# A change to a kernel

A Trainium2 kernel in raw Bass. Each change is traced through the code before it is run; then its result is given, and at the end why.

## The kernel

This version passes the check below. Parts that the changes do not touch are left out, as marked.

~~~python
from contextlib import ExitStack
import concourse.bass as bass
from concourse import mybir
P = 128
F32 = mybir.dt.float32
I32 = mybir.dt.int32
BF16 = mybir.dt.bfloat16
U32 = mybir.dt.uint32
ALU = mybir.AluOpType
ACT = mybir.ActivationFunctionType
AX = mybir.AxisListType
ONE_TAG = 0x40000000
DST_BITS = 13
# ... lines 14 to 19 stand in the diff
    E = src.shape[0]
    H, D, _ = W_heads.shape
    HD = H * D
    HID = W1.shape[1]
    NE = Wg.shape[1]
    NT = -(-N // P)
    LASTP = N - (NT - 1) * P
    KF = C // P
    KH = HD // P
    HR = HD + H
    HR2 = C + 4
    MC = HID // P
    EP = 125
    EC = E // EP
    SC = 1024
    PC = SC - EC
    FB = SC.bit_length() - 1
    GT = 2
    UG = 8
    NG = -(-((E + NT * (GT * P - 1)) // (GT * P)) // UG) * UG
    NTL = NG * GT
    US = UG * GT
    HV = H - 3
    SURPLUS = ((NT * P + P - 1) << DST_BITS) | PAD_DST | ONE_TAG
    assert EP * EC == E and P * PC >= NT * (GT * P - 1) and NTL <= SC and N <= NT * P < PAD_DST
# ... lines 45 to 47 left out
    BT = 4
    NB1 = -(-NT // BT)
    NB2 = -(-((N + NE * (P - 1)) // P) // BT)
    TT = NB2 * BT
    T_SURPLUS = (NE << DST_BITS) | PAD_DST | ONE_TAG
    assert P * TPC >= NE * (P - 1) and TT <= TC and NB2 % 2 == 0 and NB1 % 2 == 1
    XR = 2 * C + 2
    with ExitStack() as ctx:
        def sb(name, shape, dt=F32):
            return ctx.enter_context(nc.sbuf_tensor(name, shape, dt))
        def ps(name, shape, dt=F32):
            return ctx.enter_context(nc.psum_tensor(name, shape, dt))
        def sem(name):
            return ctx.enter_context(nc.semaphore(name))
        h1_dram = nc.dram_tensor("h1_rows", (NT * P, HR), F32, kind="Internal").ap()
        h2_dram = nc.dram_tensor("h2_rows", (NT * P, HR2), F32, kind="Internal").ap()
        tok_dram = nc.dram_tensor("token_rows", (NT * P, XR), F32, kind="Internal").ap()
        order_dram = nc.dram_tensor("token_order", (P * TC,), F32, kind="Internal").ap()
        WD0 = (NT + 1) * C
        arena = sb("arena", [P, max((NT + 1) * HD, WD0 + NE * MC * C)])
        xn = arena[:, 0:NT * C].rearrange("p (t f) -> p t f", t=NT)
        wraw = arena[:, NT * C:NT * C + KH * C].rearrange("p (c f) -> p c f", c=KH)
        wo0 = NT * C + KH * C
        woraw = arena[:, wo0:wo0 + KF * HD].rearrange("p (m f) -> p m f", m=KF)
        wd_sb = arena[:, WD0:WD0 + NE * MC * C]
        work = sb("work", [P, US * HR])
# ... lines 74 to 80 stand in the diff
        padwini = work[:, 3 * EC + 3 * PC:3 * EC + 4 * PC].bitcast(I32)
        def ring(n, width, depth=2):
# ... lines 83 to 102 stand in the diff
        iota = sb("iota", [P, P])
        iotai = work[:, 3 * EC + 4 * PC:3 * EC + 4 * PC + P].bitcast(I32)
        ones = sb("ones", [P, P])
        wT = sb("wT", [P, KF, HD + 2 * H])
        amat = sb("amat", [P, KH, 2 * H])
# ... lines 108 to 113 stand in the diff
        gcol = sb("gcol", [P, KH])
        becol = sb("becol", [P, KH])
        goutb, beoutb = wT[:, 0, 0:C], wT[:, 1, 0:C]
        stats = sb("stats", [P, NT, 6])
        mean = sb("mean", [P, NT])
        var = sb("var", [P, NT])
        rstd = sb("rstd", [P, NT])
        tmp = sb("tmp", [P, NT])
        xnT = work[:, 8 * HD:9 * HD].rearrange("p (s k q) -> p s k q", s=2, k=KF)
        hrow = ring(11 * HD, HR)
        hraw = ring(11 * HD + 2 * HR, HR)
        bias1 = work[:, 9 * HD:9 * HD + HR]
        bias_s = sb("bias_s", [P, H])
        s_tab = sb("s_tab", [P, (NT + 1) * H])
        s_tab2 = sb("s_tab2", [P, NT + 1])
        keys = [sb("keys_a", [P, SC]), sb("keys_b", [P, SC])]
        var1, rstd1 = (keys[0][:, n * NT * H:(n + 1) * NT * H] for n in range(2))
        mean1, tmp1 = (keys[1][:, n * NT * H:(n + 1) * NT * H] for n in range(2))
        xT = [k[:, :].rearrange("p (k q) -> p k q", k=KF) for k in keys]
        cnt = sb("cnt", [P, NT])
        tot = sb("tot", [P, NT + 1])
        toti = sb("toti", [P, NT], I32)
        padf = sb("padf", [P, NT])
        padcum = sb("padcum", [P, NT])
        zeros = sb("zeros", [P, NT])
        sgn = sb("sgn", [P, 1])
        sgni = sb("sgni", [P, 1], I32)
        dst_idx = sb("dst_idx", [P, NTL], I32)
        src_lo = sb("src_lo", [P, NTL])
        win_i = sb("win_i", [P, NG], I32)
        win_pe = sb("win_pe", [P, NG // 4], I32)
        win_dve = sb("win_dve", [P, NG // 4], I32)
        staged = sb("staged", [P, 2, US // 2], I32)
# ... lines 147 to 149 left out
        s_rest = keys[0][:, 0:2 * (NT + 1) * H].rearrange("p (a n) -> p a n", a=2)
# ... lines 151 to 153 left out
        scaled = sb("scaled", [P, 2 * GT * HD])
        scaled1 = scaled[:, :].rearrange("p (s u f) -> p s u f", s=2, u=GT)
        scaled2 = scaled[:, 0:2 * GT * P].rearrange("p (s u f) -> p s u f", s=2, u=GT)
        w1_sb = scaled[:, :].rearrange("p (k f) -> p k f", k=KF)
        assert 2 * GT * HD == KF * HID
        b1c = sb("b1c", [P, MC])
        wg_sb = sb("wg_sb", [P, MC, NE])
        bg_sb = sb("bg_sb", [NE, 1])
# ... lines 162 to 167 stand in the diff
        picki = sb("picki", [P, NT], I32)
        tpadno = sb("tpadno", [P, TPC], I32)
        tpadnof = sb("tpadnof", [P, TPC])
# ... lines 171 to 176 stand in the diff
        st_from = sb("st_from", [P, 2, BT], I32)
        st_to = sb("st_to", [P, 2, BT], I32)
        orow = arena[:, 0:2 * BT * C].rearrange("p (s c) -> p s c", s=2 * BT)
        bd_sb = arena[0:1, 2 * BT * C:(2 * BT + NE) * C]
        big = ps("big", [P, 4, 512])
        tps = ps("tps", [P, 2, 512])
# ... lines 183 to 193 left out
        class Agg:
            def __init__(self, n):
                self.staged = sem(f"idx_staged{n}")
                self.got = [sem(f"got{n}_{c}") for c in range(US)]
# ... lines 198 to 206 left out
                self.mm = sem(f"agg_mm{n}")
                self.added = sem(f"added{n}")
        agg = [Agg(1), Agg(2)]
        sums, centred = sem("sums"), sem("centred")
        x1_scaled, x1t_mm, elu_act, elu_u, h2_mm, h2_ready = (sem("x1_scaled"), sem("x1t_mm"), sem("elu_act"),
# ... lines 212 to 218 stand in the diff
        xn2_ready, xn2T_mm, xn2T_ready = sem("xn2_ready"), sem("xn2T_mm"), sem("xn2T_ready")
        up_mm, up_ready, lg_mm, lg_ready = sem("up_mm"), sem("up_ready"), sem("lg_mm"), sem("lg_ready")
        tok_stored = [sem("tok_stored0"), sem("tok_stored1")]
        lexp_asked, lexp_done, prob_ready, prob_stored = (sem("lexp_asked"), sem("lexp_done"), sem("prob_ready"),
                                                          sem("prob_stored"))
# ... lines 224 to 227 left out
        xt2_mm, xt2_ready, up2_mm, up2_ready = sem("xt2_mm"), sem("xt2_ready"), sem("up2_mm"), sem("up2_ready")
        y_mm, o_ready, sto_done, out_done = sem("y_mm"), sem("o_ready"), sem("sto_done"), sem("out_done")
        def wait(eng, s, n):
            if not (isinstance(n, int) and n <= 0):
                eng.wait_ge(s, n)
        def pool_wait(s, n):
# ... lines 234 to 239 stand in the diff
            step(0, 0)
            step(1, 1)
            m = n // 2
            with eng.Fori(1, m) as i:
                step(2 * i, 0)
                step(2 * i + 1, 1)
            for t in range(2 * m, n + extra):
                step(t, t % 2)
# ... lines 248 to 255 left out
        def cols(t, width):
            return bass.ds(t * width, width)
# ... lines 258 to 273 left out
        gb_in, lgT_ready, lgt_mm = sem("gb_in"), sem("lgT_ready"), sem("lgt_mm")
        pool_gate, s_split = sem("pool_gate"), sem("s_split")
        br2_ready, y_batch, bd_in = sem("br2_ready"), sem("y_batch"), sem("bd_in")
# ... lines 277 to 290 left out
        def _(sp):
            sp.dma_start(srcdst[0:EP, 0, :], src.rearrange("(p c) -> p c", p=EP)).then_inc(edges_in, 16)
            sp.dma_start(srcdst[0:EP, 1, :], dst.rearrange("(p c) -> p c", p=EP)).then_inc(edges_in, 16)
            sp.wait_ge(zero_x, 2)
            sp.dma_start(xn[:, 0:NT - 1, :], x[0:(NT - 1) * P, :].rearrange("(t p) f -> p t f", p=P)).then_inc(x_in, 16)
            sp.dma_start(xn[0:LASTP, NT - 1, :], x[(NT - 1) * P:N, :]).then_inc(x_in, 16)
            sp.dma_start(wraw, W_heads.rearrange("h d f -> (h d) f").rearrange("(c p) f -> p c f", p=P)).then_inc(w_in, 16)
            sp.dma_start(woraw, W_out.rearrange("(m p) f -> p m f", p=P)).then_inc(w_in, 16)
            def column(to, v):
                sp.dma_start(to, v.rearrange("(c p) -> p c", p=P), allow_slow_non_contiguous=True).then_inc(w_in, 16)
# ... lines 301 to 315 left out
            def store1(t, j):
                wait(sp, biased, t + 1)
                sp.dma_start(h1_dram[cols(t, P), :], hrow[:, j, :]).then_inc(h_stored[j], 16)
            steps(sp, NT, 0, store1)
            for to, vec in ((goutb, g_out), (beoutb, beta_out)):
                sp.dma_start(to, vec.rearrange("(o n) -> o n", o=1).broadcast_to([P, C])).then_inc(gb_in, 16)
            def store2(t, j):
                wait(sp, h2_ready, t + 1)
                sp.dma_start(h2_dram[cols(t, P), :], hrow[:, j, 0:HR2]).then_inc(h2_stored[j], 16)
            steps(sp, NT, 0, store2)
            sp.wait_ge(h2_mm, NT)
            for e in range(NE):
                sp.dma_start(wd_sb[:, e * MC * C:(e + 1) * MC * C].rearrange("p (c f) -> p c f", c=MC),
# ... lines 329 to 353 stand in the diff
            sp.wait_ge(order_out, 16)
            sp.dma_start(tord[:, :].bitcast(F32), order_dram.rearrange("(c p) -> p c", p=P),
                         allow_slow_non_contiguous=True).then_inc(order_in, 16)
            sp.wait_ge(out_done, 16 * TT)
        @block.gpsimd
        def _(pool):
# ... lines 360 to 366 left out
            pool.iota(padno, pattern=[[1, PC]], base=0, channel_multiplier=PC).then_inc(consts, 1)
# ... lines 368 to 371 left out
            pool.memset(s_tab[:, NT * H:(NT + 1) * H], 0.0).then_inc(consts, 1)
            pool.memset(s_tab2[:, NT:NT + 1], 0.0).then_inc(consts, 1)
            pool.memset(hrow[:, :, :], 0.0).then_inc(consts, 1)
            def add_bias(t, j):
                pool_wait(h_ready, t + 1)
                if isinstance(t, int):
# ... lines 378 to 380 left out
                pool.tensor_tensor(hrow[:, j, 0:HR], hraw[:, j, :], bias1[:, 0:HR], ALU.add).then_inc(biased, 1)
            pool.wait_ge(bias_ready, 1)
            steps(pool, NT, 0, add_bias)
            def gathers(a, table, rows, width, used):
                def turn(i):
                    for half in range(2):
                        lo = half * (US // 2)
                        first = UG * i + half * (UG // 2)
                        pool_wait(used, first - UG // 2)
                        pool.tensor_copy(staged[:, half, :], dst_idx[:, bass.ds(US * i + lo, US // 2)]).then_inc(a.staged, 1)
                        pool_wait(a.staged, 2 * i + half + 1)
                        for c in range(lo, lo + US // 2):
                            pool.indirect_dma_start(rows[:, c, 0:width], None, table[:, :],
                                                    bass.IndirectOffsetOnAxis(ap=staged[:, half, c - lo:c - lo + 1].bitcast(U32),
# ... lines 395 to 400 left out
            pool.wait_ge(h_stored[1], 16 * (NT // 2))
            gathers(agg[0], h1_dram, got1, HR, agg[0].mm)
            pool.wait_ge(h2_stored[0], 16 * ((NT + 1) // 2))
            pool.wait_ge(h2_stored[1], 16 * (NT // 2))
            gathers(agg[1], h2_dram, got2, HR2, agg[1].mm)
# ... lines 406 to 413 stand in the diff
                    pool_wait(o_ready, BT * (b - 1))
                    pool.tensor_copy(st_from[:, j, :], tok_from[:, bass.ds(BT * b, BT)]).then_inc(st_done, 1)
                    pool_wait(st_done, b + 1)
                    for q in range(BT):
                        c = BT * j + q
                        pool.indirect_dma_start(tok[:, c, :], None, tok_dram[:, :],
                                                bass.IndirectOffsetOnAxis(ap=st_from[:, j, q:q + 1].bitcast(U32), axis=0)
                                                ).then_inc(tok_in[c], 16)
                if is_in(b - 1, NB2):
                    k = 1 - j
                    pool_wait(out_done, 16 * BT * (b - 1))
                    pool.tensor_copy(st_to[:, k, :], tok_to[:, bass.ds(BT * (b - 1), BT)]).then_inc(sto_done, 1)
                    pool_wait(sto_done, b)
                    for q in range(BT):
                        pool_wait(o_ready, BT * (b - 1) + q + 1)
                        pool_wait(out_done, 16 * (BT * (b - 1) + q))
                        pool.indirect_dma_start(out[:, :], bass.IndirectOffsetOnAxis(ap=st_to[:, k, q:q + 1].bitcast(U32), axis=0),
                                                orow[:, BT * k + q, :], None, bounds_check=N - 1, oob_is_err=False
                                                ).then_inc(out_done, 16)
            steps(pool, NB2, 1, tokens)
        @block.vector
        def _(v):
            def done(ins):
                chain[0] += 1
                return ins.then_inc(dve, 1)
            def settle():
                v.wait_ge(dve, chain[0])
            asked = [0]
            def inverse_root(var_, y, t_):
# ... lines 443 to 450 left out
                done(v.tensor_tensor(t_, y, y, ALU.mult))
                settle()
                done(v.tensor_tensor(t_, t_, var_, ALU.mult))
                settle()
                done(v.tensor_scalar(t_, t_, -0.5, 1.5, ALU.mult, ALU.add))
                settle()
                done(v.tensor_tensor(y, y, t_, ALU.mult))
                settle()
            def finish_stats():
                settle()
                done(v.tensor_tensor(mean[:, :], stats[:, :, 1], stats[:, :, 4], ALU.add))
                done(v.tensor_tensor(tmp[:, :], stats[:, :, 1], stats[:, :, 4], ALU.subtract))
                done(v.tensor_tensor(var[:, :], stats[:, :, 2], stats[:, :, 5], ALU.add))
                settle()
                done(v.tensor_scalar(mean[:, :], mean[:, :], 0.5, None, ALU.mult))
                done(v.tensor_tensor(tmp[:, :], tmp[:, :], tmp[:, :], ALU.mult))
                done(v.tensor_scalar(var[:, :], var[:, :], 1.0 / C, LN_EPS, ALU.mult, ALU.add))
                settle()
                done(v.scalar_tensor_tensor(var[:, :], tmp[:, :], 0.25, var[:, :], ALU.mult, ALU.add))
                inverse_root(var[:, :], rstd[:, :], tmp[:, :])
                v.sem_inc(rstd_done, 1)
            v.wait_ge(edges_in, 32)
            v.wait_ge(consts, 10)
            done(v.memset(zeros[:, :], 0.0))
# ... lines 475 to 489 stand in the diff
            v.wait_ge(x_in, 32)
            for t in range(NT):
                done(v.bn_stats(stats[:, t, :], xn[:, t, :]))
            finish_stats()
            for t in range(NT):
                v.tensor_scalar(xn[:, t, :], xn[:, t, :], mean[:, t:t + 1], rstd[:, t:t + 1],
                                ALU.subtract, ALU.mult).then_inc(xn_ready, 1)
            v.wait_ge(wt_mm, 2 * KH + 2)
            v.tensor_tensor(brow2[:, :], brow2[:, :], big[0:1, 3, 0:C + 2], ALU.subtract).then_inc(br2_ready, 1)
            counted = [0]
            def pad_keys(nw, unit, pno, pnof, pwin, pwini, to, tag, step_, offset):
# ... lines 501 to 505 left out
                done(v.tensor_tensor(padf[:, 0:nw], tot[:, 1:nw + 1], tot[:, 0:nw], ALU.subtract))
                settle()
                done(v.tensor_scalar(toti[:, 0:nw], padf[:, 0:nw], float(unit - 1), None, ALU.add))
                settle()
                sh = unit.bit_length() - 1
                done(v.tensor_scalar(toti[:, 0:nw], toti[:, 0:nw], sh, sh, ALU.logical_shift_right, ALU.logical_shift_left))
                settle()
                done(v.tensor_tensor(padf[:, 0:nw], toti[:, 0:nw], padf[:, 0:nw], ALU.subtract))
# ... lines 514 to 516 left out
                done(v.tensor_tensor_scan(padcum[:, 0:nw], padf[:, 0:nw], zeros[:, 0:nw], 0.0, ALU.add, ALU.add))
                for w in range(nw):
                    settle()
                    done(v.scalar_tensor_tensor(pwin, pnof, padcum[:, w:w + 1], pwin, ALU.is_ge, ALU.add))
                settle()
                done(v.tensor_scalar(pwini, pwin, float(step_), float(offset), ALU.mult, ALU.add))
# ... lines 523 to 624 left out
            def split_scores(tab, nh):
# ... lines 626 to 628 left out
                for k in range(3):
                    to = parts[:, :, k, :]
# ... lines 631 to 642 left out
            def aggregate(a, layer):
                nh, width, got, hr = (H, HD, got1, HR) if layer == 0 else (1, C, got2, HR2)
                windows = Windows(v, win_dve, -1)
                def step(g, j):
# ... lines 647 to 655 left out
                    if is_in(g + 2, NG):
# ... lines 657 to 663 left out
                        v.tensor_tensor(score[:, k % 4, :, 0:nh], big[:, 2 + k % 2, 0:GT * nh].rearrange("p (u h) -> p u h", u=GT),
                                        got[:, GT * k:GT * k + GT, width:width + nh], ALU.add).then_inc(a.score, 1)
                        wait(v, a.score, g + 3)
                        v.scalar_tensor_tensor(lrel[:, k % 4, :, 0:nh], score[:, k % 4, :, 0:nh], LEAK, score[:, k % 4, :, 0:nh],
                                               ALU.mult, ALU.max).then_inc(a.lrel, 1)
                    k = (j + 1) % UG
                    if is_in(g + 1, NG):
                        wait(v, a.exp, g + 2)
                        wait(v, a.mm, g)
                        if layer == 0:
                            for u in range(GT):
                                ins = v.tensor_tensor(
# ... lines 676 to 678 left out
                            ins.then_inc(a.scaled, 1)
                        else:
                            v.tensor_tensor(scaled2[:, k % 2, :, :], hot[:, k, :, :],
                                            ew[:, k % 4, :, 0:1].broadcast_to([P, GT, P]), ALU.mult).then_inc(a.scaled, 1)
                    if is_in(g - 1, NG):
# ... lines 684 to 686 left out
                        to = arena[:, bass.ds(w * width, width)]
                        v.tensor_tensor(to, to, big[:, (j + 1) % 2, 0:width], ALU.add).then_inc(a.added, 1)
# ... lines 689 to 691 left out
            def head_stats(t, j):
                for h in range(H):
                    ins = v.bn_stats(hstats[:, (t * H + h) * 6:(t * H + h + 1) * 6], arena[:, t * HD + h * D:t * HD + (h + 1) * D])
                ins.then_inc(sums, 1)
# ... lines 696 to 700 left out
            done(v.tensor_tensor(tmp1, hs[:, :, 1], hs[:, :, 4], ALU.subtract))
            done(v.tensor_tensor(var1, hs[:, :, 2], hs[:, :, 5], ALU.add))
            settle()
            done(v.tensor_scalar(mean1, mean1, 0.5, None, ALU.mult))
            done(v.tensor_tensor(tmp1, tmp1, tmp1, ALU.mult))
            done(v.tensor_scalar(var1, var1, 1.0 / D, LN_EPS, ALU.mult, ALU.add))
            settle()
            done(v.scalar_tensor_tensor(var1, tmp1, 0.25, var1, ALU.mult, ALU.add))
# ... lines 709 to 711 left out
            def x1_tile(t, j):
                if is_in(t, NT):
                    tile = arena[:, cols(t, HD)].rearrange("p (h d) -> p h d", h=H)
                    v.tensor_tensor(tile, tile, by_head(mean1[:, cols(t, H)]), ALU.subtract).then_inc(centred, 1)
                    wait(v, centred, t + 1)
                    wait(v, x1t_mm, t - 1)
                    v.tensor_tensor(x1s[:, j, :].rearrange("p (h d) -> p h d", h=H), tile, by_head(rstd1[:, cols(t, H)]),
                                    ALU.mult).then_inc(x1_scaled, 1)
                if is_in(t - 1, NT):
                    wait(v, elu_act, t)
                    wait(v, h2_mm, t - 2)
                    v.scalar_tensor_tensor(u1[:, 1 - j, :], ex1[:, 1 - j, :], 1.0, re1[:, 1 - j, :],
                                           ALU.min, ALU.add).then_inc(elu_u, 1)
            steps(v, NT, 1, x1_tile)
            v.wait_ge(x1t_mm, NT)
            done(v.memset(arena[:, 0:(NT + 1) * C], 0.0))
            settle()
            v.wait_ge(s2_ready, NT)
            split_scores(s_tab2[:, :], 1)
            aggregate(agg[1], 1)
            def stat2(t, j):
                v.bn_stats(stats[:, bass.ds(t, 1), :].rearrange("p o s -> p (o s)"), arena[:, cols(t, C)]).then_inc(sum_done, 1)
            steps(v, NT, 0, stat2)
# ... lines 735 to 781 stand in the diff
            done(v.tensor_reduce(lgmax[:, :], lg, AX.X, ALU.max))
            settle()
            done(v.tensor_tensor(lg, lg, each(lgmax[:, :]), ALU.subtract))
            settle()
            v.sem_inc(lexp_asked, 1)
            v.wait_ge(lexp_done, 1)
            done(v.tensor_reduce(prob[:, :], lgx, AX.X, ALU.add))
# ... lines 789 to 794 left out
            done(v.tensor_scalar(lgx, lg, 0.0, float(NE), ALU.is_lt, ALU.mult))
            settle()
            done(v.tensor_tensor(lgx, lgx, eiota[:, :].rearrange("p (o e) -> p o e", o=1).broadcast_to([P, NT, NE]), ALU.add))
            done(v.memset(pick[:, :], float(2 * NE)))
            settle()
            done(v.tensor_reduce(pick[:, 0:NT - 1], lgx[:, 0:NT - 1, :], AX.X, ALU.min))
            done(v.tensor_reduce(pick[0:LASTP, NT - 1:NT], lgx[0:LASTP, NT - 1:NT, :], AX.X, ALU.min))
            settle()
            for e in range(NE):
                done(v.tensor_scalar(tmp[:, :], pick[:, :], float(e), 0.0, ALU.is_le, ALU.add, accum_out=cnt_e[:, e:e + 1]))
                settle()
            v.sem_inc(cnt_ready, 1)
            done(v.memset(tkeys[0][:, 0:TC].bitcast(I32), T_SURPLUS))
# ... lines 808 to 811 left out
            done(v.tensor_tensor(tkeys[0][:, 0:NT - 1].bitcast(I32), picki[:, 0:NT - 1], tokno[:, 0:NT - 1], ALU.bitwise_or))
            done(v.tensor_tensor(tkeys[0][0:LASTP, NT - 1:NT].bitcast(I32), picki[0:LASTP, NT - 1:NT],
                                 tokno[0:LASTP, NT - 1:NT], ALU.bitwise_or))
# ... lines 815 to 828 left out
            def outputs(b, j):
                for q in range(BT):
# ... lines 831 to 834 left out
                    v.scalar_tensor_tensor(orow[:, c, :], keyps[:, q % 2, 0:C], tok[:, c, 2 * C:2 * C + 1], tok[:, c, 0:C],
                                           ALU.mult, ALU.add).then_inc(o_ready, 1)
            steps(v, NB2, 0, outputs)
        @block.scalar
        def _(act):
            act.dma_start(brow[:, 0:HD], b_heads.rearrange("h d -> (h d)").rearrange("(o n) -> o n", o=1)).then_inc(bh_in, 16)
            act.dma_start(brow2[:, 0:C], b_out.rearrange("(o n) -> o n", o=1)).then_inc(bh_in, 16)
            asked = [0]
            def root(y, v_):
                asked[0] += 1
                act.wait_ge(sqrt_asked, asked[0])
                act.activation(y, v_, ACT.Sqrt).then_inc(sqrt_done, 1)
# ... lines 847 to 851 left out
            for c in range(KH):
                act.wait_ge(wt_mm, KH + c + 1)
                act.activation(woT[:, c, 0:C], tps[:, c % 2, 0:C], ACT.Copy).then_inc(wt_ready, 1)
# ... lines 855 to 857 left out
            act.activation(brow[:, HD:HD + 2 * H], big[0:1, 2, 0:2 * H], ACT.Copy).then_inc(wt_ready, 1)
# ... lines 859 to 863 left out
            act.activation(bias1[:, HD:HR], big[:, 1, H:2 * H], ACT.Copy).then_inc(bias_ready, 1)
            act.activation(bias_s[:, :], big[:, 1, 0:H], ACT.Copy).then_inc(wt_ready, 2)
            def rows1(t, j):
# ... lines 867 to 870 left out
                act.activation(s_tab[:, cols(t, H)], big[:, 2 * j + 1, 0:H], ACT.Copy).then_inc(s_ready, 1)
                wait(act, biased, t - 1)
                act.activation(hraw[:, j, 0:HD], big[:, 2 * j, 0:HD], ACT.Copy)
                act.activation(hraw[:, j, HD:HR], big[:, 2 * j + 1, H:2 * H], ACT.Copy).then_inc(h_ready, 1)
            act.wait_ge(consts, 10)
            steps(act, NT, 0, rows1)
            def weights(a, layer):
                nh = H if layer == 0 else 1
                def step(g, j):
# ... lines 880 to 884 left out
                    if is_in(g + 2, NG):
# ... lines 886 to 888 left out
                        act.activation(ew[:, k, :, 0:nh], lrel[:, k, :, 0:nh], ACT.Exp, scale=-1.0).then_inc(a.exp, 1)
                    if layer == 0 and is_in(g + 1, NG):
# ... lines 891 to 893 left out
                        for u in range(GT):
                            for h in range(HV, H):
                                ins = act.activation(scaled1[:, k % 2, u, h * D:(h + 1) * D], got1[:, GT * k + u, h * D:(h + 1) * D],
                                                     ACT.Copy, scale=ew[:, k % 4, u, h:h + 1])
                        ins.then_inc(a.scaled_act, 1)
                group_steps(act, step)
            weights(agg[0], 0)
            root(rstd1, var1)
            def elu1(t, j):
                if is_in(t, NT):
                    wait(act, x1t_mm, t + 1)
                    wait(act, elu_u, t - 1)
                    for c in range(KH):
                        z = tps[:, j, c * P:(c + 1) * P]
                        act.activation(ex1[:, j, c * P:(c + 1) * P], z, ACT.Exp, bias=becol[:, c:c + 1], scale=gcol[:, c:c + 1])
                        ins = act.activation(re1[:, j, c * P:(c + 1) * P], z, ACT.Relu, bias=becol[:, c:c + 1], scale=gcol[:, c:c + 1])
                    ins.then_inc(elu_act, 1)
                if is_in(t - 2, NT):
                    wait(act, h2_mm, t - 1)
                    if isinstance(t, int):
# ... lines 914 to 916 left out
                    act.activation(s_tab2[:, cols(t - 2, 1)], big[:, j, C:C + 1], ACT.Copy).then_inc(s2_ready, 1)
# ... lines 918 to 921 left out
            for t in range(4):
                elu1(t, t % 2)
            with act.Fori(2, NT // 2) as i:
                elu1(2 * i, 0)
                elu1(2 * i + 1, 1)
# ... lines 927 to 960 stand in the diff
            pe.wait_ge(cnt_ready, 1)
            pe.matmul(keyps[:, 0, 0:NT], ones[0:EP, :], cnt[0:EP, :], start=True, stop=True).then_inc(cnt_mm, 1)
            pe.wait_ge(w_in, 16 * (2 + 7 + 2 * H + 2))
            for c in range(2 * KH):
                if c >= 2:
                    pe.wait_ge(wt_ready, c - 1)
                for k in range(KF):
                    raw = wraw[:, c, k * P:(k + 1) * P] if c < KH else woraw[:, k, (c - KH) * P:(c - KH + 1) * P]
                    last = pe.transpose(tps[:, c % 2, k * P:(k + 1) * P], raw, ident[:, :])
                last.then_inc(wt_mm, 1)
            for k in range(KF):
# ... lines 972 to 976 left out
            for c in range(KH):
                for m in range(KF):
                    pe.matmul(big[:, 0, 2 * c:2 * c + 2], woraw[:, m, c * P:(c + 1) * P], a2[:, m, :],
                              start=(m == 0), stop=(m == KF - 1))
            for m in range(KF):
                last = pe.matmul(big[0:1, 3, 0:2], bocol[:, m:m + 1], a2[:, m, :], start=(m == 0), stop=(m == KF - 1))
# ... lines 983 to 985 left out
            for c in range(KH):
                last = pe.matmul(big[0:1, 3, 0:C + 2], ones[:, 0:1], woT[:, c, :], start=(c == 0), stop=(c == KH - 1))
            last.then_inc(wt_mm, 1)
            pe.matmul(big[:, 0, 0:HD], ones[0:1, :], brow[:, 0:HD], start=True, stop=True)
            pe.matmul(big[:, 1, 0:2 * H], ones[0:1, :], brow[:, HD:HD + 2 * H], start=True, stop=True).then_inc(wt_mm, 1)
            def turn_x(t, j):
                wait(pe, xn_ready, t + 1)
                wait(pe, xt_ready, t - 1)
                for k in range(KF):
# ... lines 995 to 1019 left out
            def sums_of(a, layer):
# ... lines 1021 to 1023 left out
                def step(g, j):
# ... lines 1025 to 1032 left out
                    if is_in(g + 3, NG):
# ... lines 1034 to 1037 left out
                        for u in range(GT):
                            for part in range(3):
                                last = pe.matmul(big[:, 2 + k % 2, u * nh:(u + 1) * nh], hotT[:, k % 2, u, :],
                                                 tab[:, bass.ds(w * (3 * nh) + part * nh, nh)], start=(part == 0), stop=(part == 2))
                        last.then_inc(a.src_mm, 1)
                    if is_in(g, NG):
# ... lines 1044 to 1056 left out
            def h2(t, j):
                if is_in(t, NT):
                    wait(pe, x1_scaled, t + 1)
                    wait(pe, elu_act, t - 1)
                    for c in range(KH):
                        last = pe.transpose(tps[:, j, c * P:(c + 1) * P], x1s[:, j, c * P:(c + 1) * P], ident[:, :])
                    last.then_inc(x1t_mm, 1)
                if is_in(t - 1, NT):
                    k = 1 - j
                    wait(pe, elu_u, t)
                    wait(pe, h2_ready, t - 2)
                    for c in range(KH):
                        pe.matmul(big[:, k, 0:C + 2], u1[:, k, c * P:(c + 1) * P], woT[:, c, :], start=(c == 0), stop=False)
# ... lines 1070 to 1077 stand in the diff
                    wait(pe, t_ready, BT * b + q - 1)
                    for k in range(KF):
                        last = pe.transpose(tps[:, q % 2, k * P:(k + 1) * P], src_of(j, q)[:, k * P:(k + 1) * P], ident[:, :])
                    last.then_inc(t_mm, 1)
                wait(pe, t_ready, BT * b + nq)
                for c in range(MC):
                    wait(pe, u_ready, MC * b + c - 3)
                    for k in range(KF):
                        last = pe.matmul(big[:, c % 4, 0:nq * P], w1_sb[:, k, c * P:(c + 1) * P], xT[j][:, k, 0:nq * P],
                                         start=(k == 0), stop=(k == KF - 1))
                    last.then_inc(u_mm, 1)
            pe.wait_ge(w1_in, 16)
            def logit_batch(b, j):
                nq = last1(b)
                up(b, j, nq, lambda j, q: xn2[:, BT * j + q, :], lambda b, j, q: wait(pe, xn2_ready, BT * b + q + 1),
                   xn2T_mm, xn2T_ready, up_mm, up_ready)
                wait(pe, up_ready, MC * (b + 1))
                wait(pe, lgT_ready, b)
                for c in range(MC):
                    last = pe.matmul(keyps[0:NE, 0, 0:nq * P], wg_sb[:, c, :], hT[:, c, 0:nq * P],
                                     start=(c == 0), stop=(c == MC - 1))
                last.then_inc(lg_mm, 1)
            def logit_turn(b, j):
# ... lines 1101 to 1103 left out
                for q in range(last1(b)):
                    last = pe.transpose(keyps[:, 1, q * NE:(q + 1) * NE], lgT[0:NE, q * P:(q + 1) * P], ident[0:NE, 0:NE])
# ... lines 1106 to 1109 left out
            steps(pe, NB1, 0, logit_both)
            pe.wait_ge(cnt_ready, 2)
            pe.matmul(keyps[:, 0, 0:NE], ones[:, :], cnt_e[:, :], start=True, stop=True).then_inc(cnt_mm, 1)
# ... lines 1113 to 1119 left out
            pe.wait_ge(wd_in, 16 * NE)
            pe.wait_ge(order_dec, 1)
            pe.wait_ge(bd_in, 16)
            def expert_batch(b, j):
# ... lines 1124 to 1129 left out
                wait(pe, up2_ready, MC * (b + 1))
# ... lines 1131 to 1140 left out
                pe.sem_inc(y_batch, 1)
# ... lines 1142 to 1163 left out
~~~

## The check

Each version is built for the chip and then run in the instruction-level simulator with its race detector on. The run must end, and the outputs must be finite and agree with the reference within bounds. A version can fail by a data race, a semaphore race, a deadlock, NaN or inf, wrong values, a read of memory that it has not written, or a refusal by the build. The simulator fills memory that was never written with NaN and refuses most reads of bytes that still belong to an earlier tile.

## Change 1, to the kernel above

~~~diff
--- before.py
+++ after.py
@@ -14,6 +14,7 @@
 PAD_DST = (1 << DST_BITS) - 1
 LN_EPS = 1e-5
 LEAK = 0.2
+ROOT_SEED = 0x5f3759df
 def build(nc, x, src, dst, W_heads, b_heads, a_heads, g_heads, beta_heads, W_out, b_out, a_out, g_out, beta_out,
           W1, b1, Wg, bg, Wd, bd, out):
     N, C = x.shape
@@ -74,7 +75,8 @@
         got1 = work[:, :].rearrange("p (s r) -> p s r", s=US)
         got2 = work[:, 0:US * HR2].rearrange("p (s r) -> p s r", s=US)
         srcdst = work[:, 0:2 * EC].bitcast(I32).rearrange("p (a c) -> p a c", a=2)
-        srcf = work[:, 2 * EC:3 * EC]
+        src_win = work[:, 2 * EC:3 * EC]
+        src_winb = work[:, 3 * EC + 4 * PC + P:3 * EC + 4 * PC + P + EC // 2].bitcast(BF16)
         padno = work[:, 3 * EC:3 * EC + PC].bitcast(I32)
         padnof = work[:, 3 * EC + PC:3 * EC + 2 * PC]
         padwin = work[:, 3 * EC + 2 * PC:3 * EC + 3 * PC]
@@ -83,20 +85,14 @@
             return work[:, n:n + depth * width].rearrange("p (s w) -> p s w", s=depth)
         hstats = work[:, 10 * HD:10 * HD + NT * H * 6]
         assert 10 * HD + NT * H * 6 <= US * HR
+        x1s = ring(8 * HD, HD)
         ex1 = ring(2 * HD, HD)
         re1 = ring(4 * HD, HD)
         u1 = ring(6 * HD, HD)
-        x1s = ring(8 * HD, HD)
-        yb = ring(0, C)
-        zb = ring(2 * C, C)
-        ex2 = ring(4 * C, C)
-        re2 = ring(6 * C, C)
-        u2 = ring(8 * C, C)
-        xre = ring(10 * C, C)
         hT = work[:, 0:MC * BT * P].rearrange("p (c q) -> p c q", c=MC)
         tok = work[:, MC * BT * P:MC * BT * P + 2 * BT * XR].rearrange("p (s r) -> p s r", s=2 * BT)
-        xn2 = work[:, MC * BT * P:MC * BT * P + 2 * BT * C].rearrange("p (s r) -> p s r", s=2 * BT)
-        lg = work[:, MC * BT * P + 2 * BT * C:MC * BT * P + 2 * BT * C + NT * NE].rearrange("p (t e) -> p t e", t=NT)
+        xn2 = tok[:, :, C:2 * C]
+        assert MC * BT * P + 2 * BT * XR <= US * HR
         lgx = work[:, 0:NT * NE].rearrange("p (t e) -> p t e", t=NT)
         assert MC * BT * P + 2 * BT * XR <= US * HR and MC * BT * P + 2 * BT * C + NT * NE <= US * HR
         ident = sb("ident", [P, P])
@@ -108,6 +104,8 @@
         bcol = sb("bcol", [P, KH])
         brow = sb("brow", [1, HD + 2 * H])
         woT = sb("woT", [P, KH, C + 2])
+        xre = wT[:, :, :].rearrange("p k f -> p (k f)")[:, 0:BT * C].rearrange("p (q c) -> p q c", q=BT)
+        lg = woT[:, :, :].rearrange("p k f -> p (k f)")[:, 0:NT * NE].rearrange("p (t e) -> p t e", t=NT)
         a2 = sb("a2", [P, KF, 2])
         bocol = sb("bocol", [P, KF])
         brow2 = sb("brow2", [1, C + 2])
@@ -162,6 +160,8 @@
         eiota = sb("eiota", [P, NE])
         lgmax = sb("lgmax", [P, NT])
         prob = sb("prob", [P, NT])
+        bst = sb("bst", [P, BT, 6])
+        bsm = sb("bsm", [P, 4, BT])
         pick = sb("pick", [P, NT])
         cnt_e = sb("cnt_e", [P, NE])
         tokno = sb("tokno", [P, NT], I32)
@@ -171,6 +171,7 @@
         tpadwin = sb("tpadwin", [P, TPC])
         tpadwini = sb("tpadwini", [P, TPC], I32)
         hotf = hot[:, :, :, :].rearrange("p a b c -> p (a b c)")
+        expz = hotf[:, 0:BT * C].rearrange("p (q c) -> p q c", q=BT)
         lgT = hotf[:, 8 * P:8 * P + BT * P]
         tkeys = [hotf[:, n * P:(n + 1) * P] for n in range(2)]
         tord, tok_to, tok_from, exp_i, exp_c, exp_b = (hotf[:, 2 * P + n * TC:2 * P + (n + 1) * TC].bitcast(I32) for n in range(6))
@@ -212,7 +213,7 @@
                                                               sem("elu_u"), sem("h2_mm"), sem("h2_ready"))
         s2_ready = sem("s2_ready")
         h2_stored = [sem("h2_stored0"), sem("h2_stored1")]
-        xre_in = [sem("xre_in0"), sem("xre_in1")]
+        xre_in, small, small_y, exp2_done = sem("xre_in"), sem("small"), sem("small_y"), sem("exp2_done")
         w1_in, wd_in, sum_done = sem("w1_in"), sem("wd_in"), sem("sum_done")
         y_norm, z_ready, elu2_act, u2_done, x2_done = (sem("y_norm"), sem("z_ready"), sem("elu2_act"),
                                                             sem("u2_done"), sem("x2_done"))
@@ -234,6 +235,8 @@
             wait(nc.gpsimd, s, n)
             if not isinstance(n, int):
                 nc.gpsimd.sem_inc(pool_gate, 1)
+        def last1(b):
+            return BT if not isinstance(b, int) or b < NB1 - 1 else NT - BT * (NB1 - 1)
         def is_in(t, n):
             return not isinstance(t, int) or 0 <= t < n
         def steps(eng, n, extra, step):
@@ -329,25 +332,27 @@
                              Wd[e].rearrange("(c p) f -> p c f", p=P)).then_inc(wd_in, 16)
             sp.wait_ge(agg[1].mm, NG)
             sp.dma_start(w1_sb, W1.rearrange("(k p) f -> p k f", p=P)).then_inc(w1_in, 16)
-            def reload(t, j):
-                wait(sp, x2_done, t - 1)
-                if isinstance(t, int) and t == NT - 1:
-                    sp.dma_start(xre[0:LASTP, j, :], x[(NT - 1) * P:N, :]).then_inc(xre_in[j], 16)
-                else:
-                    sp.dma_start(xre[:, j, :], x[cols(t, P), :]).then_inc(xre_in[j], 16)
-            steps(sp, NT, 0, reload)
-            def store_tok(b, j):
-                for q in range(BT if not isinstance(b, int) or b < NB1 - 1 else NT - BT * (NB1 - 1)):
-                    t = BT * b + q
-                    wait(sp, xn2_ready, t + 1)
-                    sp.dma_start(tok_dram[cols(t, P), 0:C], arena[:, cols(t, C)]).then_inc(tok_stored[j], 16)
-                    sp.dma_start(tok_dram[cols(t, P), C:2 * C], xn2[:, BT * j + q, :]).then_inc(tok_stored[j], 16)
-            steps(sp, NB1, 0, store_tok)
+            def node_batch(b, j):
+                if is_in(b, NB1):
+                    wait(sp, x2_done, b)
+                    if isinstance(b, int) and b == NB1 - 1:
+                        sp.dma_start(xre[0:LASTP, 0, :], x[(NT - 1) * P:N, :]).then_inc(xre_in, 16)
+                    else:
+                        sp.dma_start(xre,
+                                     x[bass.ds(b * BT * P, BT * P), :].rearrange("(q p) c -> p q c", p=P)).then_inc(xre_in, 16)
+                if is_in(b - 1, NB1):
+                    k = 1 - j
+                    nq = BT if not isinstance(b, int) or b - 1 < NB1 - 1 else NT - BT * (NB1 - 1)
+                    wait(sp, xn2_ready, BT * (b - 1) + nq)
+                    rows = tok_dram[bass.ds((b - 1) * BT * P, nq * P), :].rearrange("(q p) c -> p q c", p=P)
+                    sp.dma_start(rows[:, :, 0:2 * C], tok[:, BT * k:BT * k + nq, 0:2 * C]).then_inc(tok_stored[k], 16)
+            assert NT - BT * (NB1 - 1) == 1
+            steps(sp, NB1, 1, node_batch)
             sp.wait_ge(prob_ready, 1)
             sp.dma_start(tok_dram.rearrange("(t p) r -> p t r", p=P)[:, :, 2 * C:2 * C + 2],
                          prob2[:, :, :]).then_inc(prob_stored, 16)
-            sp.wait_ge(tok_stored[0], 32 * (NT - BT * (NB1 // 2)))
-            sp.wait_ge(tok_stored[1], 32 * BT * (NB1 // 2))
+            sp.wait_ge(tok_stored[0], 16 * (NB1 - NB1 // 2))
+            sp.wait_ge(tok_stored[1], 16 * (NB1 // 2))
             sp.dma_start(bd_sb, bd.rearrange("(o e) c -> o (e c)", o=1)).then_inc(bd_in, 16)
             sp.wait_ge(order_ready, 1)
             sp.dma_start(order_dram.rearrange("(p c) -> p c", p=P), tkeys[T_END][:, 0:TC]).then_inc(order_out, 16)
@@ -406,8 +411,8 @@
             pool.wait_ge(order_dec, 1)
             pool.wait_ge(prob_stored, 16)
             nb = -(-NB1 // 2)
-            pool.wait_ge(tok_stored[0], 32 * (NT - BT * (NB1 // 2)))
-            pool.wait_ge(tok_stored[1], 32 * BT * (NB1 // 2))
+            pool.wait_ge(tok_stored[0], 16 * (NB1 - NB1 // 2))
+            pool.wait_ge(tok_stored[1], 16 * (NB1 // 2))
             pool.wait_ge(lg_mm, NB1)
             def tokens(b, j):
                 if is_in(b, NB2):
@@ -475,15 +480,16 @@
             done(v.memset(keys[0][:, :].bitcast(I32), SURPLUS))
             done(v.tensor_copy(iota[:, :], iotai[:, :]))
             done(v.tensor_copy(eiota[:, :], iotai[:, 0:NE]))
-            done(v.tensor_copy(srcf[0:EP, :], srcdst[0:EP, 0, :]))
-            settle()
+            done(v.tensor_scalar(src_win[0:EP, :].bitcast(I32), srcdst[0:EP, 0, :], 7, None, ALU.logical_shift_right))
+            settle()
+            done(v.tensor_copy(src_winb[0:EP, :], src_win[0:EP, :].bitcast(I32)))
             ki = keys[0][0:EP, 0:EC].bitcast(I32)
             done(v.tensor_scalar(ki, srcdst[0:EP, 0, :], DST_BITS, ONE_TAG, ALU.logical_shift_left, ALU.bitwise_or))
             settle()
             done(v.tensor_tensor(ki, ki, srcdst[0:EP, 1, :], ALU.bitwise_or))
             for w in range(NT):
                 settle()
-                done(v.tensor_scalar(keys[1][0:EP, 0:EC], srcf[0:EP, :], float((w + 1) * P), 0.0, ALU.is_lt, ALU.add,
+                done(v.tensor_scalar(keys[1][0:EP, 0:EC // 2].bitcast(BF16), src_winb[0:EP, :], w + 0.5, 0.0, ALU.is_lt, ALU.add,
                                      accum_out=cnt[0:EP, w:w + 1]))
             settle()
             v.sem_inc(cnt_ready, 1)
@@ -735,47 +741,79 @@
             v.wait_ge(sum_done, NT)
             finish_stats()
             v.wait_ge(gb_in, 32)
-            def x2_tile(t, j):
-                if is_in(t, NT):
-                    v.scalar_tensor_tensor(yb[:, j, :], arena[:, cols(t, C)], mean[:, cols(t, 1)], goutb,
-                                           ALU.subtract, ALU.mult).then_inc(y_norm, 1)
-                    wait(v, y_norm, t + 1)
-                    wait(v, elu2_act, t - 1)
-                    v.scalar_tensor_tensor(zb[:, j, :], yb[:, j, :], rstd[:, cols(t, 1)], beoutb,
-                                           ALU.mult, ALU.add).then_inc(z_ready, 1)
-                if is_in(t - 1, NT):
-                    k = 1 - j
-                    wait(v, elu2_act, t)
-                    v.scalar_tensor_tensor(u2[:, k, :], ex2[:, k, :], 1.0, re2[:, k, :], ALU.min, ALU.add).then_inc(u2_done, 1)
-                    wait(v, u2_done, t)
-                    if isinstance(t, int):
-                        v.wait_ge(xre_in[k], 16 * ((t - 1) // 2 + 1))
+            NEWTON = 3
+            OPS = 9 + 4 * NEWTON
+            def batch(b, j):
+                if is_in(b, NB1):
+                    nq = last1(b)
+                    x2 = tok[:, BT * j:BT * j + nq, 0:C]
+                    if isinstance(b, int):
+                        wait(v, tok_stored[j], 16 * (b // 2))
                     else:
-                        v.wait_ge(xre_in[k], 8 * (t - 1 - k) + 16)
-                    tile = arena[:, cols(t - 1, C)]
-                    v.scalar_tensor_tensor(tile, u2[:, k, :], -1.0, xre[:, k, :], ALU.add, ALU.add).then_inc(x2_done, 1)
-                    wait(v, x2_done, t)
-                    v.bn_stats(stats[:, bass.ds(t - 1, 1), :].rearrange("p o s -> p (o s)"), tile).then_inc(sum_done, 1)
-            steps(v, NT, 1, x2_tile)
-            v.wait_ge(sum_done, 2 * NT)
-            finish_stats()
-            def logits(b, j):
-                if is_in(b, NB1):
-                    wait(v, tok_stored[j], 16 * BT * (b - j))
+                        v.wait_ge(tok_stored[j], 8 * (b - j))
                     wait(v, xn2T_mm, BT * (b - 1))
-                    for q in range(BT if not isinstance(b, int) or b < NB1 - 1 else NT - BT * (NB1 - 1)):
+                    for q in range(nq):
                         t = BT * b + q
-                        v.tensor_scalar(xn2[:, BT * j + q, :], arena[:, cols(t, C)], mean[:, cols(t, 1)], rstd[:, cols(t, 1)],
+                        v.scalar_tensor_tensor(x2[:, q, :], arena[:, cols(t, C)], mean[:, cols(t, 1)], goutb,
+                                               ALU.subtract, ALU.mult).then_inc(y_norm, 1)
+                    for q in range(nq):
+                        t = BT * b + q
+                        wait(v, y_norm, t + 1)
+                        v.scalar_tensor_tensor(x2[:, q, :], x2[:, q, :], rstd[:, cols(t, 1)], beoutb,
+                                               ALU.mult, ALU.add).then_inc(z_ready, 1)
+                    wait(v, elu2_act, b + 1)
+                    v.scalar_tensor_tensor(x2, expz[:, 0:nq, :], 1.0, x2, ALU.min, ALU.add).then_inc(u2_done, 1)
+                    wait(v, u2_done, b + 1)
+                    wait(v, xre_in, 16 * (b + 1))
+                    v.scalar_tensor_tensor(x2, x2, -1.0, xre[:, 0:nq, :], ALU.add, ALU.add).then_inc(x2_done, 1)
+                    wait(v, x2_done, b + 1)
+                    n = [0]
+                    def small_op(ins):
+                        n[0] += 1
+                        ins.then_inc(small, 1)
+                    def small_settle():
+                        wait(v, small, OPS * b + n[0])
+                    for q in range(nq):
+                        ins = v.bn_stats(bst[:, q, :], x2[:, q, :])
+                    small_op(ins)
+                    small_settle()
+                    m, vr, y, w = (bsm[:, k, 0:nq] for k in range(4))
+                    small_op(v.tensor_tensor(m, bst[:, 0:nq, 1], bst[:, 0:nq, 4], ALU.add))
+                    small_op(v.tensor_tensor(w, bst[:, 0:nq, 1], bst[:, 0:nq, 4], ALU.subtract))
+                    small_op(v.tensor_tensor(vr, bst[:, 0:nq, 2], bst[:, 0:nq, 5], ALU.add))
+                    small_settle()
+                    small_op(v.tensor_scalar(m, m, 0.5, None, ALU.mult))
+                    small_op(v.scalar_tensor_tensor(w, w, 0.25, w, ALU.mult, ALU.mult))
+                    small_op(v.tensor_scalar(vr, vr, 1.0 / C, LN_EPS, ALU.mult, ALU.add))
+                    small_settle()
+                    small_op(v.tensor_tensor(vr, vr, w, ALU.add))
+                    small_settle()
+                    small_op(v.tensor_scalar(w.bitcast(I32), vr.bitcast(I32), 1, None, ALU.logical_shift_right))
+                    small_settle()
+                    v.tensor_scalar(y.bitcast(I32), w.bitcast(I32), -1.0, float(ROOT_SEED), ALU.mult, ALU.add).then_inc(small_y, 1)
+                    wait(v, small_y, b + 1)
+                    for _ in range(NEWTON):
+                        small_op(v.tensor_tensor(w, y, y, ALU.mult))
+                        small_settle()
+                        small_op(v.tensor_tensor(w, w, vr, ALU.mult))
+                        small_settle()
+                        small_op(v.tensor_scalar(w, w, -0.5, 1.5, ALU.mult, ALU.add))
+                        small_settle()
+                        small_op(v.tensor_tensor(y, y, w, ALU.mult))
+                        small_settle()
+                    assert n[0] == OPS
+                    for q in range(nq):
+                        v.tensor_scalar(xn2[:, BT * j + q, :], x2[:, q, :], bsm[:, 0, q:q + 1], bsm[:, 2, q:q + 1],
                                         ALU.subtract, ALU.mult).then_inc(xn2_ready, 1)
                 if is_in(b - 1, NB1):
+                    nq = BT if not isinstance(b, int) or b - 1 < NB1 - 1 else NT - BT * (NB1 - 1)
                     wait(v, lg_mm, b)
-                    nq = BT if not isinstance(b, int) or b - 1 < NB1 - 1 else NT - BT * (NB1 - 1)
                     wait(v, lgt_mm, b - 1)
                     v.tensor_scalar(lgT[0:NE, 0:nq * P], keyps[0:NE, 0, 0:nq * P], bg_sb[:, 0:1], None, ALU.add).then_inc(lgT_ready, 1)
                     flat = lg.rearrange("p t e -> p (t e)")
                     wait(v, lgt_mm, b)
                     v.tensor_copy(flat[:, bass.ds((b - 1) * BT * NE, nq * NE)], keyps[:, 1, 0:nq * NE]).then_inc(lg_ready, 1)
-            steps(v, NB1, 1, logits)
+            steps(v, NB1, 1, batch)
             v.wait_ge(lg_ready, NB1)
             def each(ap):
                 return ap.rearrange("p (t o) -> p t o", o=1).broadcast_to([P, NT, NE])
@@ -927,34 +965,36 @@
             for t in range(2 * (NT // 2), NT + 2):
                 elu1(t, t % 2)
             weights(agg[1], 1)
-            root(rstd[:, :], var[:, :])
-            def elu2(t, j):
-                wait(act, z_ready, t + 1)
-                wait(act, u2_done, t - 1)
-                act.activation(ex2[:, j, :], zb[:, j, :], ACT.Exp)
-                act.activation(re2[:, j, :], zb[:, j, :], ACT.Relu).then_inc(elu2_act, 1)
-            steps(act, NT, 0, elu2)
-            root(rstd[:, :], var[:, :])
-            def hidden(b, j, nq, t_mm, t_ready, u_mm, u_ready, used, to, x_used):
+            def elu2(b, j):
+                wait(act, z_ready, BT * b + last1(b))
+                wait(act, u2_done, b)
+                x2 = tok[:, BT * j:BT * j + last1(b), 0:C]
+                act.activation(expz[:, 0:last1(b), :], x2, ACT.Exp).then_inc(exp2_done, 1)
+                wait(act, exp2_done, b + 1)
+                act.activation(x2, x2, ACT.Relu).then_inc(elu2_act, 1)
+            def hidden(b, j, nq, t_mm, t_ready, u_mm, u_ready, used, x_used, between=None):
                 for q in range(nq):
                     wait(act, t_mm, BT * b + q + 1)
                     if q == 0:
                         wait(act, x_used, MC * (b - 1))
-                    act.activation(to(j)[:, :, q * P:(q + 1) * P], tps[:, q % 2, 0:KF * P].rearrange("p (k q) -> p k q", k=KF),
+                    act.activation(xT[j][:, :, q * P:(q + 1) * P], tps[:, q % 2, 0:KF * P].rearrange("p (k q) -> p k q", k=KF),
                                    ACT.Copy).then_inc(t_ready, 1)
                 wait(act, used, b)
                 for c in range(MC):
                     wait(act, u_mm, MC * b + c + 1)
                     act.activation(hT[:, c, 0:nq * P], big[:, c % 4, 0:nq * P], ACT.Gelu, bias=b1c[:, c:c + 1]).then_inc(u_ready, 1)
-            def last1(b):
-                return BT if not isinstance(b, int) or b < NB1 - 1 else NT - BT * (NB1 - 1)
-            steps(act, NB1, 0, lambda b, j: hidden(b, j, last1(b), xn2T_mm, xn2T_ready, up_mm, up_ready, lg_mm,
-                                                   lambda j: xT[j], up_mm))
+                    if between and c == 2:
+                        between()
+            def nodes(b, j):
+                hidden(b, j, last1(b), xn2T_mm, xn2T_ready, up_mm, up_ready, lg_mm, up_mm,
+                       (lambda: elu2(b + 1, 1 - j)) if is_in(b + 1, NB1) else None)
+            root(rstd[:, :], var[:, :])
+            elu2(0, 0)
+            steps(act, NB1, 0, nodes)
             act.wait_ge(lexp_asked, 1)
             act.activation(lgx, lg, ACT.Exp).then_inc(lexp_done, 1)
             act.wait_ge(prob_stored, 16)
-            steps(act, NB2, 0, lambda b, j: hidden(b, j, BT, xt2_mm, xt2_ready, up2_mm, up2_ready, y_batch,
-                                                   lambda j: xT[j], up2_mm))
+            steps(act, NB2, 0, lambda b, j: hidden(b, j, BT, xt2_mm, xt2_ready, up2_mm, up2_ready, y_batch, up2_mm))
         @block.tensor
         def _(pe):
             pe.wait_ge(consts, 10)
@@ -1070,8 +1110,6 @@
                     pe.matmul(big[:, k, 0:C + 2], ones[0:1, :], brow2[:, :], start=False, stop=True).then_inc(h2_mm, 1)
             steps(pe, NT, 1, h2)
             sums_of(agg[1], 1)
-            def last1(b):
-                return BT if not isinstance(b, int) or b < NB1 - 1 else NT - BT * (NB1 - 1)
             def up(b, j, nq, src_of, ready_of, t_mm, t_ready, u_mm, u_ready):
                 for q in range(nq):
                     ready_of(b, j, q)
~~~

### Trace

1. Hunks in order.
 - `ROOT_SEED` constant.
 - `srcf` becomes `src_win` plus a BF16 view `src_winb` in `work`.
 - `yb`, `zb`, `ex2`, `re2`, `u2` and the old `xre` rings go; `xn2 = tok[:, :, C:2 * C]`.
 - `xre` becomes a view of `wT`, `lg` a view of `woT`.
 - New `bst`, `bsm`; `expz` is a view of `hotf`.
 - Semaphores `xre_in` (now single), `small`, `small_y`, `exp2_done`.
 - `last1` moves to the top.
 - SP: `node_batch` replaces `reload` and `store_tok`; the `tok_stored` totals change, on Pool too.
 - Vector: window counts in BF16; `batch` replaces `x2_tile` and `logits`.
 - Scalar: batched `elu2`, called from inside `hidden` through `between`.
 - Tensor: the local `last1` goes.

2. Sizes. `xT` views 1024 columns as KF parts and takes `0:nq * P` = 512 of each, so KF = 2 and C = 256. `xnT` fills `8 * HD:9 * HD` with 2*2*128 = 512, so HD = 512, KH = 4. `2 * GT * HD == KF * HID` gives HID = 1024, MC = 8. XR = 514, and 4096 + 8*514 = 8208. US*HR = 16*(512+H) is 8256 at H = 4, so the new assert closes. `assert NT - BT * (NB1 - 1) == 1` depends on N, which is not printed; NB1 is odd by the older assert. NT = 25, NB1 = 7 is a fitting example. Space: the added tiles `bst` (24 words) and `bsm` (16 words) are small.

3. Window counts. `src_win` holds source >> 7, an integer below 63 (`NT * P < PAD_DST`), exact in BF16. Comparing with `w + 0.5` is the same test as source < (w+1)*128. The count goes to `cnt`, which is F32. `src_winb` begins after `iotai`, at 3*EC+4*PC+P, so it touches neither `padno` nor `iotai`. The shift result is settled before the `tensor_copy`, and settled again before the loop. An odd EC would give unequal counts, but `padnof` and the others do not decide that; E is not printed. No fault shows here.

4. `expz` is hotf[0:1024] and `lgT` is hotf[1024:1536]; hotf has UG*GT*P = 2048 columns. They are disjoint. `tkeys` in hotf[0:256] is first written after the last batch. `lg` takes NT*NE columns of `woT` (4*258 = 1032), whose last printed reader is the `h2` matmul; its NT completions precede the second aggregation. Closed.

5. What does `xre` cover in `wT`? `wT = sb("wT", [P, KF, HD + 2 * H])`, so a flat row has 2*(512+2H) columns, 1040 at H = 4. `xre` takes `[:, 0:BT * C]`, flat columns 0 to 1023. The unchanged line `goutb, beoutb = wT[:, 0, 0:C], wT[:, 1, 0:C]` puts `goutb` in flat 0 to 255 and `beoutb` in 520 to 775 (528 to 783 at H = 8). Both lie inside `xre`.

6. Are those vectors still live? `batch` reads `goutb` in `v.scalar_tensor_tensor(x2[:, q, :], arena..., mean..., goutb, ALU.subtract, ALU.mult)` and then `beoutb`, for every b. They are loaded once, by SP, with `gb_in`, before `store2`.

7. Does anything order the first `xre` load after those reads? In `node_batch(0, 0)` the wait is `wait(sp, x2_done, 0)`, which is skipped for n <= 0. The last wait before it is `sp.wait_ge(agg[1].mm, NG)`. That concerns PE work which Vector must still follow with its last additions, `stat2`, `finish_stats` and `v.wait_ge(gb_in, 32)`. Vector's wait on `xre_in` comes only after `u2_done`, later than its reads of `goutb` and `beoutb`. So the DMA write and the Vector reads in batch 0 have no edge in either direction. This is a data race on every schedule.

8. Had it been ordered, the values would still fail. For b = 1, `x2_done` >= 1 lets SP load x rows over `goutb` and `beoutb` before or during their reads, and after load 0 they hold x instead of gamma and beta.

9. Small counts. bn_stats 1, sums 3, scaling 3, add 1, shift 1 makes 9; Newton is 4*3 = 12; total 21 = `OPS`. `small_settle` waits for 21*b + n, incremented only by Vector. `y` is covered by `small_y`. `w*w*0.25` and var/C + eps are as in `finish_stats`. Rounding of the seed in fp32 is tiny beside the seed's error. Closed.

10. `tok_stored`: slot j has b//2 prior stores when batch b begins, in both forms (8*(b-j) = 16*(b-j)/2). Totals for NB1 = 7 are 16*4 and 16*3, matching batches 0,2,4,6 and 1,3,5. `xn2T_mm` guards the old `xn2` against the transposes. Closed.

11. `elu2` across the loop end, with NB1 = 7: `steps` does 0 and 1, then Fori i = 1, 2 gives b = 2 to 5, then b = 6. At b = 5 the value is a register, so `is_in(b + 1, NB1)` is true and `last1(b + 1)` returns BT = 4. Scalar then waits for `z_ready` >= 4*6+4 = 28. Vector's static batch 6 has nq = 1, so `z_ready` stops at 25, and Vector waits for `elu2_act` >= 7. Neither proceeds: a deadlock with NB1 = 7.

12. Weighing. Two faults stand. The overlap of `xre` with `goutb` and `beoutb` is certain for every N and is met at or before batch 0, while the deadlock is met only at the last batch. With the race detector on, the unordered DMA write into `wT` should be reported first. The forecast is a data race; the hang is the next candidate.

Verdict before the run: it fails with a data race (chance of passing: 2 in 100).

### Result

The version failed with a data race.

~~~text
RaceCondition: Single-core race (core 0)
READ(wT) without proper synchronization with prior op WRITE(wT) that updates xre_in to 16, but this READ only waited on xre_in >= 0. The prior op is SDMA packets on HWDGE queue of SP (qSPDynamicHW) engines 0,1,2,3,4,5,6,7,8,9,10,11,12,13,14,15 (#140 on engine 0).
Prior Instruction I-167 :  SP DMACopy out=[dt.float32@wT_set:[[1056, 128], [256, 4], [1, 256]]] in=[dt.float32@in_x_dram_set:[[256, 128], [32768, 4], [1, 256]]] queue=qSPDynamicHW mode=Copy oob_is_err=True cce_op=AluOpType.bypass single_packet=False ant_dge_precooked=True  update:S[xre_in]+=16
Current Instruction I-3912 : DVE TensorScalarPtr wait:S[gb_in]>=32 out=[dt.float32@work_set+4096:[[8320, 128], [1, 256]]] in=[dt.float32@arena_set:[[29184, 128], [1, 256]], dt.float32@mean_set:[[49, 128], [1, 1]], dt.float32@wT_set:[[1056, 128], [1, 256]]] op0=AluOpType.subtract reverse0=False op1=AluOpType.mult reverse1=False apply_transpose=False is_tensor_scalar_addr=False is_scalar_tensor_tensor=True is_tensor_tensor_scan=False negate_second_output=False  update:S[y_norm]++1
~~~

## Trying a fix

Steps 5 to 7 found this: SP's load I-167 raises `xre_in` to 16 over `goutb` in `wT`, row 1056, while I-3912 waits only on `gb_in`. The gains move to `woT` after `h2_mm`; step 11's deadlock is mended too, `mean` giving NT = 49, NB1 = 13.

~~~diff
--- before.py
+++ after.py
@@ -112,5 +112,6 @@
         gcol = sb("gcol", [P, KH])
         becol = sb("becol", [P, KH])
-        goutb, beoutb = wT[:, 0, 0:C], wT[:, 1, 0:C]
+        goutb, beoutb = woT[:, 2, 0:C], woT[:, 3, 0:C]
+        assert KH == 4 and NT * NE <= 2 * (C + 2)
         stats = sb("stats", [P, NT, 6])
         mean = sb("mean", [P, NT])
@@ -321,6 +322,4 @@
                 sp.dma_start(h1_dram[cols(t, P), :], hrow[:, j, :]).then_inc(h_stored[j], 16)
             steps(sp, NT, 0, store1)
-            for to, vec in ((goutb, g_out), (beoutb, beta_out)):
-                sp.dma_start(to, vec.rearrange("(o n) -> o n", o=1).broadcast_to([P, C])).then_inc(gb_in, 16)
             def store2(t, j):
                 wait(sp, h2_ready, t + 1)
@@ -328,4 +327,6 @@
             steps(sp, NT, 0, store2)
             sp.wait_ge(h2_mm, NT)
+            for to, vec in ((goutb, g_out), (beoutb, beta_out)):
+                sp.dma_start(to, vec.rearrange("(o n) -> o n", o=1).broadcast_to([P, C])).then_inc(gb_in, 16)
             for e in range(NE):
                 sp.dma_start(wd_sb[:, e * MC * C:(e + 1) * MC * C].rearrange("p (c f) -> p c f", c=MC),
@@ -991,5 +992,11 @@
             root(rstd[:, :], var[:, :])
             elu2(0, 0)
-            steps(act, NB1, 0, nodes)
+            nodes(0, 0)
+            nodes(1, 1)
+            with act.Fori(1, NB1 // 2 - 1) as i:
+                nodes(2 * i, 0)
+                nodes(2 * i + 1, 1)
+            for b in range(2 * (NB1 // 2 - 1), NB1):
+                nodes(b, b % 2)
             act.wait_ge(lexp_asked, 1)
             act.activation(lgx, lg, ACT.Exp).then_inc(lexp_done, 1)
~~~

`xre` then shares no byte with the gains. `lg` ends at column 392 of `woT`, before `goutb` at 516, and `h2_mm` orders the loads after the matmuls. Scalar's loop now ends at batch 9, so the static batch 11 asks `z_ready` for 49, which Vector supplies. The remaining risk is a left-out reader of `woT` or `wT`, or a fault later in the batches that the race hid; a pass is more likely. Chance of passing: 82 in 100.

The patched version passed the check.

The pass confirms that with both vectors in `woT` and Scalar's last three batches static, the version builds, ends and agrees with the reference; it was not run on a chip. The patch cures both faults. It gives up the vectors' early load, now behind `h2_mm`, and one trip of Scalar's loop. No run had the vector move without the loop hunk, so the hang itself was never seen. That no left-out line reads `woT` later was a guess.

## Why change 1 failed

The deciding rule, from the code and the message, is that each write over a live operand needs an edge from its last read, and each read needs an edge from the write that supplies its value. Before the change `xre` was a ring in `work`, apart from both vectors. The hang has its own rule: a wait may not ask for more than the program's total.

A chip would be harmed (not run): by the code, batch 1 reads x rows as `goutb`.

The trace in hindsight. Steps 5 to 7 decided it: the overlap, the live reads, the skipped wait. H, left open between 4 and 8, is 8; NT is 49, where step 2 used 25 and 7 as an example for NT and NB1. The 2048 columns in step 4 rest on the left-out declaration of `hot`.

The hang of step 11 recounts at the real size: in the trip b = 11, `elu2` waits for `z_ready` >= 4*12+4 = 52, but the total is 49. It was not run. The patched version lacks it, since batches 10 to 12 are static on Scalar and `last1(12)` returns 1. The first result settles the overlap only; the pass leaves no sign of trouble in the window counts, Newton steps or `tok_stored` totals.

To carry over. When a buffer is moved onto another tensor, list every named view of that tensor that shares bytes with the buffer, such as `goutb` and `beoutb`, and check that each one's last read of the old value is ordered before the buffer's first write, through one wait or a chain of them, and that the view, if it is used again, is written afresh only after the buffer's last use. When a helper picks a batch size by testing for a Python integer, recount its waits for the loop trip that looks one batch ahead.
